# Setup stage: redistribution of the loading DMAs and their waits over the sync, scalar and GpSimd queues, and a later clear of the accumulator tail

A Trainium2 kernel in raw Bass, reviewed for correctness before it was run.

## The reference

~~~python
import numpy as np
import jax
import jax.numpy as jnp
def _softmax(x, axis=-1):
    return jax.nn.softmax(x, axis=axis)
def _gelu(x):
    return jax.nn.gelu(x, approximate=True)
def _silu(x):
    return jax.nn.silu(x)
def _sigmoid(x):
    return jax.nn.sigmoid(x)
def _layernorm(x, axis=-1, eps=1e-05):
    m = jnp.mean(x, axis=axis, keepdims=True)
    v = jnp.var(x, axis=axis, keepdims=True)
    return (x - m) / jnp.sqrt(v + eps)
def _scatter_add(tgt, idx, src, axis=0):
    return tgt.at[idx].add(src)
def _segment_sum(src, seg, n):
    return jax.ops.segment_sum(src, seg, n)
kernel_name = 'mk_gps_d1_gnn_r8_3eda02'
def setup_inputs(seed: int=0):
    np.random.seed(seed)
    _w = jnp.asarray
    def _rec_inputs():
        import jax
        import jax.numpy as jnp
        _gk = jax.random.key(seed)
        x = -0.0003713 + 1 * jax.random.normal(jax.random.fold_in(_gk, 1), (6250, 256), jnp.float32)
        src = jax.random.randint(jax.random.fold_in(_gk, 2), (200000,), 0, 6250, jnp.int32)
        dst = jax.random.randint(jax.random.fold_in(_gk, 3), (200000,), 0, 6250, jnp.int32)
        _o = jnp.argsort(dst, stable=True)
        src = src[_o]
        dst = dst[_o]
        return (x, src, dst)
    x, src, dst = _rec_inputs()
    def _L0_gnn_setup():
        import jax, jax.numpy as jnp
        import numpy as np
        N = 6250
        E = 100000
        H = 8
        C = 32
        HS = H * C
        NEG_SLOPE = 0.2
        EPS = 1e-16
        key = jax.random.key(seed)
        ks = jax.random.split(key, 6)
        x = jax.random.normal(ks[0], (N, HS), dtype=jnp.float32)
        edge_index = jax.random.randint(ks[1], (2, E), 0, N, dtype=jnp.int64)
        W = jax.random.normal(ks[2], (HS, HS), dtype=jnp.float32) * (1.0 / np.sqrt(HS))
        att_src = jax.random.normal(ks[3], (H, C), dtype=jnp.float32) * (1.0 / np.sqrt(C))
        att_dst = jax.random.normal(ks[4], (H, C), dtype=jnp.float32) * (1.0 / np.sqrt(C))
        bias = jax.random.normal(ks[5], (HS,), dtype=jnp.float32) * 0.02
        return {'x': x, 'edge_index': edge_index, 'W': W, 'att_src': att_src, 'att_dst': att_dst, 'bias': bias}
    _L0_gnn_all = _L0_gnn_setup()
    _L0_gnn_in = {k: v for k, v in _L0_gnn_all.items() if k in ('W', 'att_src', 'att_dst', 'bias')}
    del _L0_gnn_all
    def _L0_mix_setup():
        import jax, jax.numpy as jnp
        import numpy as np
        A, Bc, Cc = (0.5, 1.0, 1.0)
        H = 8
        EPS = 1e-12
        def _normalize(t):
            n = jnp.linalg.norm(t, axis=-1, keepdims=True)
            return t / jnp.maximum(n, EPS)
        key = jax.random.key(seed)
        ks = jax.random.split(key, 5)
        B, N, C = (8, 256, 256)
        D = C // H
        x = jax.random.normal(ks[0], (B, N, C), dtype=jnp.float32)
        Wqkv = jax.random.normal(ks[1], (3 * H * D, C), dtype=jnp.float32) * 0.02
        bqkv = jnp.zeros((3 * H * D,), dtype=jnp.float32)
        Wproj = jax.random.normal(ks[2], (C, H * D), dtype=jnp.float32) * 0.02
        bproj = jnp.zeros((C,), dtype=jnp.float32)
        temperature = jnp.ones((1, H, 1, 1), dtype=jnp.float32)
        return {'x': x, 'Wqkv': Wqkv, 'bqkv': bqkv, 'Wproj': Wproj, 'bproj': bproj, 'temperature': temperature}
    _L0_mix_all = _L0_mix_setup()
    _L0_mix_in = {k: v for k, v in _L0_mix_all.items() if k in ('Wqkv', 'bqkv', 'Wproj', 'bproj', 'temperature')}
    del _L0_mix_all
    def _L0_ffn_setup():
        import jax, jax.numpy as jnp
        import numpy as np
        B, S, H, F, E, K = (8, 512, 256, 512, 16, 2)
        EPS = 1e-05
        key = jax.random.key(seed)
        ks = jax.random.split(key, 9)
        sc = 0.02
        return {'x': jax.random.normal(ks[0], (B, S, H), dtype=jnp.float32), 'gate_w': jax.random.normal(ks[1], (H, E), dtype=jnp.float32) * sc, 'gate_b': jnp.zeros((E,), dtype=jnp.float32), 'w1': jax.random.normal(ks[2], (E, H, F), dtype=jnp.float32) * sc, 'b1': jnp.zeros((E, F), dtype=jnp.float32), 'w2': jax.random.normal(ks[3], (E, F, H), dtype=jnp.float32) * sc, 'b2': jnp.zeros((E, H), dtype=jnp.float32), 'gamma': jnp.ones((H,), dtype=jnp.float32), 'beta': jnp.zeros((H,), dtype=jnp.float32)}
    _L0_ffn_all = _L0_ffn_setup()
    _L0_ffn_in = {k: v for k, v in _L0_ffn_all.items() if k in ('gate_w', 'gate_b', 'w1', 'b1', 'w2', 'b2', 'gamma', 'beta')}
    del _L0_ffn_all
    return {'x': x, 'src': src, 'dst': dst, 'L0_gnn_W': _L0_gnn_in['W'], 'L0_gnn_att_src': _L0_gnn_in['att_src'], 'L0_gnn_att_dst': _L0_gnn_in['att_dst'], 'L0_gnn_bias': _L0_gnn_in['bias'], 'L0_mix_Wqkv': _L0_mix_in['Wqkv'], 'L0_mix_bqkv': _L0_mix_in['bqkv'], 'L0_mix_Wproj': _L0_mix_in['Wproj'], 'L0_mix_bproj': _L0_mix_in['bproj'], 'L0_mix_temperature': _L0_mix_in['temperature'], 'L0_ffn_gate_w': _L0_ffn_in['gate_w'], 'L0_ffn_gate_b': _L0_ffn_in['gate_b'], 'L0_ffn_w1': _L0_ffn_in['w1'], 'L0_ffn_b1': _L0_ffn_in['b1'], 'L0_ffn_w2': _L0_ffn_in['w2'], 'L0_ffn_b2': _L0_ffn_in['b2'], 'L0_ffn_gamma': _L0_ffn_in['gamma'], 'L0_ffn_beta': _L0_ffn_in['beta']}
def reference(x, src, dst, L0_gnn_W, L0_gnn_att_src, L0_gnn_att_dst, L0_gnn_bias, L0_mix_Wqkv, L0_mix_bqkv, L0_mix_Wproj, L0_mix_bproj, L0_mix_temperature, L0_ffn_gate_w, L0_ffn_gate_b, L0_ffn_w1, L0_ffn_b1, L0_ffn_w2, L0_ffn_b2, L0_ffn_gamma, L0_ffn_beta):
    import jax
    import jax.numpy as jnp
    def _L0_gnn_ref(x, edge_index, W, att_src, att_dst, bias):
        import jax, jax.numpy as jnp
        import numpy as np
        N = 6250
        E = 100000
        H = 8
        C = 32
        HS = H * C
        NEG_SLOPE = 0.2
        EPS = 1e-16
        src, dst = (edge_index[0], edge_index[1])
        xw = (x @ W).reshape(N, H, C)
        a_src = jnp.einsum('nhc,hc->nh', xw, att_src)
        a_dst = jnp.einsum('nhc,hc->nh', xw, att_dst)
        e = a_src[src] + a_dst[dst]
        e = jax.nn.leaky_relu(e, NEG_SLOPE)
        m = jax.ops.segment_max(e, dst, num_segments=N)
        m = jnp.where(jnp.isfinite(m), m, 0.0)
        ex = jnp.exp(e - m[dst])
        denom = jax.ops.segment_sum(ex, dst, num_segments=N)
        alpha = ex / (denom[dst] + EPS)
        msg = xw[src] * alpha[:, :, None]
        out = jax.ops.segment_sum(msg, dst, num_segments=N)
        out = out.reshape(N, HS) + bias
        return jax.nn.relu(out)
    def _L0_mix_ref(x, Wqkv, bqkv, Wproj, bproj, temperature):
        import jax, jax.numpy as jnp
        import numpy as np
        A, Bc, Cc = (0.5, 1.0, 1.0)
        H = 8
        EPS = 1e-12
        def _normalize(t):
            n = jnp.linalg.norm(t, axis=-1, keepdims=True)
            return t / jnp.maximum(n, EPS)
        B, N, C = x.shape
        D = C // H
        scale = float(D) ** 0.25
        qkv = (x @ Wqkv.T + bqkv).reshape(B, N, 3, H, D)
        qkv = jnp.transpose(qkv, (2, 0, 3, 1, 4))
        q, k, v = (qkv[0], qkv[1], qkv[2])
        q = q * scale
        v1 = jnp.concatenate([jnp.ones((B, H, N, 1), dtype=v.dtype), v], axis=-1)
        qn = _normalize(q) * (scale * temperature)
        kn = _normalize(k) * scale
        vN = v1 / N
        kv_mod = jnp.einsum('bhni,bhnj,bhne->bhije', kn, kn, vN)
        kv = jnp.einsum('bhnd,bhne->bhde', kn, vN)
        vsum = jnp.sum(vN, axis=-2)[:, :, None, :]
        y = A * jnp.einsum('bhni,bhnj,bhije->bhne', qn, qn, kv_mod) + scale ** 2 * Bc * jnp.einsum('bhnd,bhde->bhne', qn, kv) + scale ** 4 * Cc * vsum
        y_norm, y = (y[..., :1], y[..., 1:])
        y = y / y_norm
        out = jnp.transpose(y, (0, 2, 1, 3)).reshape(B, N, H * D)
        return out @ Wproj.T + bproj
    def _L0_ffn_ref(x, gate_w, gate_b, w1, b1, w2, b2, gamma, beta):
        import jax, jax.numpy as jnp
        import numpy as np
        B, S, H, F, E, K = (8, 512, 256, 512, 16, 2)
        EPS = 1e-05
        gate_logits = x @ gate_w + gate_b
        topk_vals, topk_idx = jax.lax.top_k(gate_logits, K)
        topk_w = jax.nn.softmax(topk_vals, axis=-1)
        h = jax.nn.relu(jnp.einsum('bsh,ehf->bsef', x, w1) + b1)
        expert_out = jnp.einsum('bsef,efh->bseh', h, w2) + b2
        sel = jnp.take_along_axis(expert_out, topk_idx[:, :, :, None], axis=2)
        moe = jnp.sum(topk_w[..., None] * sel, axis=2)
        y = x + moe
        mu = jnp.mean(y, axis=-1, keepdims=True)
        var = jnp.var(y, axis=-1, keepdims=True)
        return (y - mu) / jnp.sqrt(var + EPS) * gamma + beta
    edge_index = jnp.stack([src, dst])
    xn = _layernorm(x, axis=-1)
    x = x + _L0_gnn_ref(xn, edge_index, L0_gnn_W, L0_gnn_att_src, L0_gnn_att_dst, L0_gnn_bias) + _L0_mix_ref(xn[None], L0_mix_Wqkv, L0_mix_bqkv, L0_mix_Wproj, L0_mix_bproj, L0_mix_temperature)[0]
    x = x + _L0_ffn_ref(_layernorm(x, axis=-1)[None], L0_ffn_gate_w, L0_ffn_gate_b, L0_ffn_w1, L0_ffn_b1, L0_ffn_w2, L0_ffn_b2, L0_ffn_gamma, L0_ffn_beta)[0]
    return x
_drawn_inputs = setup_inputs
def setup_inputs(seed=0):
    import zlib
    import numpy as np
    out = dict(_drawn_inputs(seed))
    spreads = {'L0_mix_bqkv': (0.0, 0.1),
     'L0_mix_bproj': (0.0, 0.1),
     'L0_mix_temperature': (1.0, 0.6),
     'L0_ffn_gate_b': (0.0, 0.1),
     'L0_ffn_b1': (0.0, 0.714),
     'L0_ffn_b2': (0.0, 0.1),
     'L0_ffn_gamma': (1.0, 0.2),
     'L0_ffn_beta': (0.0, 0.1)}
    factors = {'L0_gnn_bias': 3.544, 'L0_mix_Wqkv': 22.76}
    for name, (base, spread) in spreads.items():
        noise = np.random.default_rng([zlib.crc32(name.encode()), seed]).standard_normal(out[name].shape)
        drawn = base * np.exp(spread * noise) if base else spread * noise
        out[name] = jnp.asarray(drawn.astype(out[name].dtype))
    for name, factor in factors.items():
        out[name] = (out[name] * factor).astype(out[name].dtype)
    return out
~~~

## The kernel before

This version passed the check below.

Parts that the change does not touch are left out, as marked.

~~~python
from contextlib import ExitStack
import concourse.bass as bass
from concourse import mybir
F32 = mybir.dt.float32
BF16 = mybir.dt.bfloat16
I32 = mybir.dt.int32
U32 = mybir.dt.uint32
ALU = mybir.AluOpType
ACT = mybir.ActivationFunctionType
AXX = mybir.AxisListType.X
RMAX = bass.bass_isa.ReduceOp.max
P = 128
N = 6250
E = 200000
D = 256
H = 8
C = D // H
T = 50
NFULL = N // P
NREST = N - NFULL * P
BLOCKS = -(-N // P)
TILES_PER_CHUNK = 4
CHUNK = TILES_PER_CHUNK * P
FILLED = -(-E // CHUNK)
CHUNKS = 392
STEPS = FILLED + BLOCKS - 1
WIDE = TILES_PER_CHUNK * P
NO_DST = -64.0
ROW = D + H
V1 = C + 1
DIAGS = C // 2 + 1
HALF = H // 2
FEAT = (DIAGS - 1) * C
FCH = FEAT // P
WRAP = C + DIAGS - 1
NEXP, FF = 16, 512
SLOT_ROWS = 2 * P
SLOT_TILES = (2 * N - NEXP) // SLOT_ROWS + NEXP
EXP_TILES = -(-N // SLOT_ROWS) + 1
HALF_FROM = (2 * N + NEXP * (P - 1)) // SLOT_ROWS
SPARE = NEXP * EXP_TILES
XROW = D + 2
NP = T * P
WR = 4
YR = 8
assert SLOT_TILES % WR == 0 and HALF_FROM % WR == 0 and HALF_FROM >= 3 * WR
LN_EPS = 1e-5
NORM_EPS = 1e-12
TINY = 1e-37
A_COEF, B_COEF, C_COEF = 0.5, 1.0, 1.0
SCALE = float(C) ** 0.25
SLOPE = 0.2
PAD_DST = 1 << 20
R = 4
EARLY = 3
OCT = 8
GT4 = 4
GW = GT4 * P
GROUPS_Q = -(-T // GT4)
LIST_CHUNKS = 8
LIST_TILES = T - 2
SPAN = 4 * OCT
TQ = (GROUPS_Q + 1) * GT4
SCR = 2
FR = 7
PIECES = ("T0 T1 Q0 Q1 P000 P001 P002 P003 G0 P010 P011 P012 P013 G1 P020 P021 P022 P023 N0 P030 P031 P032 P033 N1 S0 P100 P101 P102 P103 "
          "P110 P111 P112 P113 P120 P121 P122 P123 P130 P131 P132 P133 S1 O0 O1").split()
PAIR_STEPS = (((5, 6), (7, 8), (10, 11), (13, 14)), ((17, 18), (19, 20), (21, 22), (23, 24)))
WEIGH_STEPS = ((7, 9, 12, 15), (19, 21, 23, 25))
# ... lines 70 to 106 left out
def gps_layer(nc, x, src, dst, gnn_W, att_src, att_dst, gnn_bias, Wqkv, bqkv, Wproj, bproj, temperature,
              gate_w, gate_b, w1, b1, w2, b2, gamma, beta, out):
    top = ExitStack()
    def sb(name, shape, dt=F32, ctx=None):
        return (ctx or top).enter_context(nc.sbuf_tensor(name, shape, dt))
    def ps(name, shape, ctx):
        return ctx.enter_context(nc.psum_tensor(name, shape, F32))
    def sem(name, ctx=None):
        return (ctx or top).enter_context(nc.semaphore(name))
    with top:
        node_rows = nc.dram_tensor("node_rows", (T * P, ROW), F32).ap()
        xn_turned = nc.dram_tensor("xn_turned", (TQ * P, D), F32).ap()
        src_lists = nc.dram_tensor("src_lists", (P, CHUNKS, TILES_PER_CHUNK), I32).ap()
        dst_pad = nc.dram_tensor("dst_pad", (CHUNKS, CHUNK), I32).ap()
        dst_bc = nc.dram_tensor("dst_bc", (4 * P, WIDE), BF16).ap()
        slot_x = nc.dram_tensor("slot_x", ((SPARE + 2) * SLOT_ROWS, XROW), F32).ap()
        moe = nc.dram_tensor("moe", (3 * NP + 2 * SLOT_ROWS, D), F32).ap()
        b1_cols = nc.dram_tensor("b1_cols", (NEXP, P, FF // P), F32).ap()
# ... lines 125 to 151 left out
        W_K = D + 2 * H
        HT = FEAT // 2
        GK = HT + 1
        G4 = 4
        SP_ = G4 * P
# ... lines 157 to 162 left out
        TC = TILES_PER_CHUNK
# ... lines 164 to 191 left out
        with ExitStack() as c:
            spare = rows_g[:].rearrange("p r u f -> p (r u f)")
            at_raw = 4 * CHUNKS
            raw = spare[:, at_raw:at_raw + 6 * D].rearrange("p (m f) -> p m f", m=6)
            raw_w = sb("raw_w", [P, 2, D], ctx=c)
            raw_p = sb("raw_p", [P, 2, D], ctx=c)
            gw_t = sb("gw_t", [P, 2, D], ctx=c)
            att_bd = sb("att_bd", [P, 2, 2 * H], ctx=c)
            zrow = sb("zrow", [P, D], ctx=c)
            pad_i = sb("pad_i", [P, CHUNK], I32, ctx=c)
            pad_s = sb("pad_s", [P, CHUNK], I32, ctx=c)
            iota_i = sb("iota_i", [P, P], I32, ctx=c)
            iota_ci = sb("iota_ci", [P, 1], I32, ctx=c)
# ... lines 205 to 207 left out
            once = sb("once", [P, 2 * C], ctx=c)
            fd = sb("fd", [1, CHUNKS], I32, ctx=c)
            fdf = sb("fdf", [1, CHUNKS], ctx=c)
            ci = sb("ci", [1, CHUNKS], I32, ctx=c)
            cf = sb("cf", [1, CHUNKS], ctx=c)
            scol = sb("scol", [P, G4], ctx=c)
            cmp = spare[:, 0:4 * CHUNKS].rearrange("p (g s) -> p g s", g=G4)
            ccol = sb("ccol", [P, G4], ctx=c)
            bcol = sb("bcol", [P, G4], ctx=c)
            b128 = sb("b128", [P, G4], ctx=c)
            cidx = sb("cidx", [P, G4], I32, ctx=c)
            needcol = sb("needcol", [P, G4], ctx=c)
            d_rows = [sb(f"d_rows{i}", [P, CHUNK], I32, ctx=c) for i in range(G4)]
            ident_bf = sb("ident_bf", [P, P], BF16, ctx=c)
            d_bf = [sb(f"d_bf{i}", [P, WIDE], BF16, ctx=c) for i in range(G4)]
# ... lines 223 to 225 left out
            p_d = ps("p_d", [P, 512], c)
            first_in = sem("first_in", c)
            chunk_nr = sem("chunk_nr", c)
            dst_padded = sem("dst_padded", c)
            g_ready = sem("g_ready", c)
            g_spread = sem("g_spread", c)
# ... lines 232 to 239 left out
            pw = ps("s1_pw", [P, 512], c)
            x_zeroed = sem("x_zeroed", c)
            x_in = [sem(f"x_in{i}", c) for i in range(4)]
            x_rest_in = sem("x_rest_in", c)
            w_in = sem("w_in", c)
            b_in = sem("b_in", c)
            att_zeroed = sem("att_zeroed", c)
            att_in = sem("att_in", c)
            pads_set = sem("pads_set", c)
            lists_padded = sem("lists_padded", c)
            scratch_out = sem("scratch_out", c)
            ident_ready = sem("ident_ready", c)
            turned = sem("turned", c)
            copied = sem("copied", c)
            watt_ready = sem("watt_ready", c)
            iotas = sem("iotas", c)
            var_ready = sem("var_ready", c)
            std_ready = sem("std_ready", c)
            sel_built = sem("sel_built", c)
            meet_turned = sem("meet_turned", c)
            block = c.enter_context(nc.Block())
            turns = []
            for kc in range(2):
                for m in range(6):
                    turns.append((raw[:, m, kc * P:(kc + 1) * P],
                                  wq_t[:, kc, m * P:(m + 1) * P] if m < 2 else w_cat[:, kc, W_K + (m - 2) * P:W_K + (m - 1) * P]))
                for m in range(2):
                    turns.append((raw_p[:, m, kc * P:(kc + 1) * P], wp_t[:, kc, m * P:(m + 1) * P]))
                    turns.append((raw_w[:, m, kc * P:(kc + 1) * P], gw_t[:, kc, m * P:(m + 1) * P]))
            @block.sync
            def _(sp):
                full = E // CHUNK
                rest = E - full * CHUNK
                even = full - full % 16
                for lo, hi in ((0, even), (even, full)):
                    sp.dma_start(fd[:, lo:hi], dst[lo * CHUNK:hi * CHUNK].rearrange("(c b) -> c b", b=CHUNK)[:, 0:1].rearrange("c a -> a c"),
                                 allow_slow_non_contiguous=True).then_inc(first_in, 16)
                sp.dma_start(fd[:, full:full + 1], dst[full * CHUNK:full * CHUNK + 1].unsqueeze(0)).then_inc(first_in, 16)
                for lo, hi in ((0, even), (even, full)):
                    sp.dma_start(dst_pad[lo:hi, :], dst[lo * CHUNK:hi * CHUNK].rearrange("(a b) -> a b", b=CHUNK)).then_inc(dst_padded, 16)
                sp.dma_start(dst_pad[full:full + 1, 0:rest], dst[full * CHUNK:E].unsqueeze(0)).then_inc(dst_padded, 16)
                sp.wait_ge(pads_set, 3)
                sp.dma_start(dst_pad[full:full + 1, rest:CHUNK], pad_i[0:1, 0:CHUNK - rest]).then_inc(dst_padded, 16)
                sp.dma_start(dst_pad[full + 1:CHUNKS, :], pad_i[0:CHUNKS - full - 1, :]).then_inc(dst_padded, 16)
                sp.wait_ge(x_zeroed, 1)
                for q in range(4):
                    n = NFULL // 4
                    sp.dma_start(resid[:, q * n:(q + 1) * n, :],
                                 x[q * n * P:(q + 1) * n * P, :].rearrange("(t p) f -> p t f", p=P)).then_inc(x_in[q], 16)
                sp.dma_start(resid[0:NREST, NFULL, :], x[NFULL * P:N, :]).then_inc(x_rest_in, 16)
                u4 = TILES_PER_CHUNK
                last = rest // u4
                sp.dma_start(src_lists[:, full:CHUNKS, :], pad_s[:, 0:(CHUNKS - full) * u4].rearrange("p (a u) -> p a u", u=u4)).then_inc(lists_padded, 16)
                lo = LIST_TILES * LIST_CHUNKS
                tail = src[lo * CHUNK:full * CHUNK].rearrange("(a b) -> a b", b=CHUNK)
                sp.dma_start(src_lists[:, lo:full, :], tail.rearrange("a (p u) -> p a u", u=u4)).then_inc(tail_out, 16)
                for t in range(T, TQ):
                    sp.dma_start(xn_turned[t * P:(t + 1) * P, :], zrow[:]).then_inc(scratch_out, 16)
                sp.wait_ge(copied, len(turns) + 1)
                sp.dma_start(b1_cols.rearrange("e p c -> p e c"), b1_t[:].rearrange("p (e c) -> p e c", e=NEXP)).then_inc(scratch_out, 16)
                for g in range(G4):
                    sp.wait_ge(rows_taken, g + 1)
                    sp.dma_start(dst_bc[g * P:(g + 1) * P, :], d_bf[g][:]).then_inc(scratch_out, 16)
                sp.wait_ge(lists_padded, 16)
                sp.dma_start(src_lists[0:last, full:full + 1, :].rearrange("p a u -> p (a u)"),
                             src[full * CHUNK:E].rearrange("(p u) -> p u", u=u4)).then_inc(tail_out, 16)
                sp.wait_ge(scratch_out, (TQ - T + G4 + 1) * 16)
            @block.gpsimd
            def _(pool):
                pool.memset(ident[:], 0.0)
                pool.memset(ones[:], 1.0)
                pool.memset(valid[:], 1.0)
                pool.iota(iota_i[:], [[1, P]], base=0, channel_multiplier=0)
                pool.iota(iota_ci[:], [[1, 1]], base=0, channel_multiplier=1).then_inc(iotas, 1)
                pool.drain()
                pool.affine_select(out=ident[:], in_=ident[:], compare_op=ALU.not_equal, fill=1.0, base=0,
                                   pattern=[[-1, P]], channel_multiplier=1).then_inc(ident_ready, 1)
                pool.affine_select(out=valid[:], in_=valid[:], compare_op=ALU.is_ge, fill=0.0, base=N - 1,
                                   pattern=[[-P, T]], channel_multiplier=-1)
                for ap, vec, n in ((b_kv, bqkv[D:3 * D], 2 * D), (b_proj, bproj, D), (b_gnn, gnn_bias, D)):
                    pool.dma_start(ap[:], bcast_rows(vec, n)).then_inc(b_in, 16)
                pool.iota(ci[:], [[1, CHUNKS]], base=0, channel_multiplier=0).then_inc(chunk_nr, 1)
                heads = temperature.rearrange("a h b c -> (a h b c)")
                for h in range(H):
                    p0 = (h % HALF) * C
                    pool.dma_start(t_col[p0:p0 + C, h // HALF:h // HALF + 1], heads[h:h + 1].unsqueeze(0).broadcast_to([C, 1])).then_inc(b_in, 16)
                pool.dma_start(bq_col[:], bqkv[0:D].rearrange("(g p) -> p g", p=P), allow_slow_non_contiguous=True).then_inc(b_in, 16)
                pool.memset(acc_flat[:, 2 * H * FEAT:T * ROW], 0.0)
                pool.wait_ge(dst_padded, 5 * 16)
                pool.wait_ge(b_ready, 1)
                for g in range(G4):
                    pool.indirect_dma_start(d_rows[g][:], None, dst_pad, bass.IndirectOffsetOnAxis(ap=cidx[:, g:g + 1], axis=0)).then_inc(rows_in[g], 16)
            @block.vector
            def _(dve):
                dve.memset(resid[:, NFULL:T, :], 0.0).then_inc(x_zeroed, 1)
                dve.memset(att_bd[:], 0.0).then_inc(att_zeroed, 1)
                dve.memset(pad_s[:], 0).then_inc(pads_set, 1)
                for g in range(G4):
                    dve.memset(d_bf[g][:], NO_DST)
                dve.memset(pad_i[:], PAD_DST).then_inc(pads_set, 1)
                dve.memset(zrow[:], 0.0).then_inc(pads_set, 1)
                dve.wait_ge(iotas, 1)
                dve.tensor_copy(iota_row[:], iota_i[:, 0:NEXP])
                dve.tensor_copy(iota_bf[:], iota_i[:])
                dve.tensor_copy(iota_col[:], iota_ci[:])
                dve.tensor_scalar(iota_neg[:], iota_ci[:], -1.0, None, ALU.mult)
                dve.wait_ge(ident_ready, 1)
                dve.tensor_copy(ident_bf[:], ident[:])
                for half in range(2):
# ... lines 349 to 354 left out
                base = once[:, 0:1]
                dve.tensor_tensor(sel_sum[:].rearrange("p (d i) -> p d i", i=C), once[:, 0:C].unsqueeze(1).broadcast_to([P, DIAGS - 1, C]),
                                  bass.AP(base.tensor, base.offset, [[base.ap[0][0], P], [1, DIAGS - 1], [1, C]]), ALU.add).then_inc(sel_built, 1)
                id4 = ident[:].rearrange("p (j a b) -> p j a b", j=HALF, a=2)
# ... lines 359 to 361 left out
                dve.tensor_tensor(meet[:, FCH, :], once[:, 0:C], once[:, DIAGS - 1:DIAGS - 1 + C], ALU.add)
                dve.memset(fd[:, E // CHUNK + 1:CHUNKS], PAD_DST)
                dve.drain()
                dve.wait_ge(first_in, 3 * 16)
                dve.wait_ge(chunk_nr, 1)
                dve.tensor_scalar(fd[:], fd[:], P.bit_length() - 1, None, ALU.arith_shift_right)
                dve.tensor_copy(cf[:], ci[:])
                for g in range(G4):
                    dve.tensor_scalar(scol[:, g:g + 1], iota_col[:], float(g * P), None, ALU.add)
                dve.drain()
                dve.tensor_copy(fdf[:], fd[:])
                dve.drain()
                dve.tensor_tensor(fdf[:], fdf[:], cf[:], ALU.add).then_inc(g_ready, 1)
                dve.wait_ge(g_spread, 1)
                for g in range(G4):
                    dve.tensor_scalar(cmp[:, g, 1:CHUNKS], p_g[:, 1:CHUNKS], scol[:, g:g + 1], None, ALU.is_le)
                dve.drain()
                dve.tensor_reduce(ccol[:], cmp[:, :, 1:CHUNKS], AXX, ALU.add)
                dve.drain()
                dve.tensor_copy(cidx[:], ccol[:])
# ... lines 382 to 420 left out
            def _(pe):
# ... lines 422 to 426 left out
                pe.wait_ge(g_ready, 1)
                pe.matmul(p_g[:, 0:CHUNKS], ones[0:1, :], fdf[:], start=True, stop=True).then_inc(g_spread, 1)
                pe.wait_ge(b_ready, 1)
                for g in range(G4):
                    for bank, at, col in ((p_b, 0, bcol), (p_need, C, needcol)):
                        mm = pe.matmul(bank[at:at + 1, g * P:(g + 1) * P], col[:, g:g + 1], ident[:], start=True, stop=True)
                mm.then_inc(b_turned, 1)
                pe.wait_ge(w_in, 5 * 16)
                for n, (a, _) in enumerate(turns):
                    if n >= 2:
                        pe.wait_ge(copied, n - 1)
                    pe.transpose(pt[n % 2][:, 0:P], a, ident[:]).then_inc(turned, 1)
                n = len(turns)
                pe.wait_ge(copied, n - 1)
                pe.transpose(pt[n % 2][:, 0:NEXP * FF // P], b1_raw[:], ident[0:NEXP * FF // P, 0:NEXP * FF // P]).then_inc(turned, 1)
                pe.wait_ge(copied, n)
                pe.wait_ge(att_in, 2 * H * 16)
                for m in range(2):
                    for kc in range(2):
                        mm = pe.matmul(pw[:, m * 2 * H:(m + 1) * 2 * H], gw_t[:, kc, m * P:(m + 1) * P], att_bd[:, kc, :],
                                       start=(kc == 0), stop=(kc == 1))
                mm.then_inc(watt_ready, 1)
                for g in range(G4):
                    pe.wait_ge(rows_taken, g + 1)
                    wait(pe, lists_ready, g)
                    for u in range(TILES_PER_CHUNK):
                        mm = pe.matmul(p_d[:, u * P:(u + 1) * P], d_bf[g][:, u * P:(u + 1) * P], ident_bf[:], start=True, stop=True)
                    mm.then_inc(rows_turned, 1)
            @block.scalar
            def _(act):
                act.dma_start(raw[:], Wqkv.rearrange("(m p) k -> p m k", p=P)).then_inc(w_in, 16)
                act.dma_start(raw_w[:], gnn_W.rearrange("(m p) k -> p m k", p=P)).then_inc(w_in, 16)
                act.dma_start(raw_p[:], Wproj.rearrange("(m p) k -> p m k", p=P)).then_inc(w_in, 16)
                act.dma_start(b1_raw[:], b1.rearrange("e (c p) -> (e c) p", p=P)).then_inc(w_in, 16)
                act.dma_start(w_cat[:, :, 0:D], gnn_W.rearrange("(c k) n -> k c n", k=P)).then_inc(w_in, 16)
                act.wait_ge(att_zeroed, 1)
                for h in range(H):
                    p0 = (h % 4) * C
                    for k, a in enumerate((att_src, att_dst)):
                        act.dma_start(att_bd[p0:p0 + C, h // 4, k * H + h:k * H + h + 1],
                                      a[h:h + 1, :].rearrange("a c -> c a")).then_inc(att_in, 16)
                for n, (_, b) in enumerate(turns):
                    act.wait_ge(turned, n + 1)
                    act.copy(b, pt[n % 2][:, 0:P]).then_inc(copied, 1)
                n = len(turns)
                act.wait_ge(turned, n + 1)
                act.copy(b1_t[:], pt[n % 2][:, 0:NEXP * FF // P]).then_inc(copied, 1)
                act.wait_ge(watt_ready, 1)
                act.copy(w_cat[:, :, D:D + 2 * H], pw[:, 0:4 * H].rearrange("p (m a) -> p m a", m=2))
                for g in range(G4):
                    act.wait_ge(rows_turned, g + 1)
                    act.copy(dst_t[:, g * P:(g + 1) * P, :].rearrange("p s u -> p u s"), p_d[:].rearrange("p (u s) -> p u s", u=4)).then_inc(lists_ready, 1)
                act.wait_ge(var_ready, 1)
                act.sqrt(rstd[:], rstd[:]).then_inc(std_ready, 1)
        def products(eng, feat, keys, wrapped, u):
            base = wrapped[:, u, 0:1]
            whole = [base.ap[0][0], P]
            return eng.tensor_tensor(feat.rearrange("p (d i) -> p d i", i=C), keys.unsqueeze(1).broadcast_to([P, DIAGS - 1, C]),
                                     bass.AP(base.tensor, base.offset, [whole, [1, DIAGS - 1], [1, C]]), ALU.mult)
        with ExitStack() as c:
            xn = [sb(f"xn{i}", [P, D], ctx=c) for i in range(2)]
            xt = [sb(f"xt{i}", [P, 2, P], ctx=c) for i in range(2)]
            row = [sb(f"row{i}", [P, ROW], ctx=c) for i in range(2)]
            kv = [sb(f"kv{i}", [P, 2 * D], ctx=c) for i in range(2)]
            sq = sb("sq", [P, D], ctx=c)
# ... lines 492 to 495 left out
            kk = [sb(f"kk{i}", [P, H, WRAP], ctx=c) for i in range(2)]
            feat = [acc_flat[:, i * H * FEAT:(i + 1) * H * FEAT].rearrange("p (u f) -> p u f", u=H) for i in range(2)]
            tail1 = [sb(f"ktail{i}", [P, 2, FEAT // 2 + 1], ctx=c) for i in range(2)]
            zeros = sb("zeros", [P, 512], ctx=c)
            gmax = sb("gmax", [P, H], ctx=c)
# ... lines 501 to 517 left out
            KV_UNITS = 5
# ... lines 519 to 545 left out
            def _(act):
# ... lines 547 to 554 left out
                def body(t, s):
                    act.wait_ge(projected, t + 1)
                    wait(act, row_out[s], (t - s) * 8)
                    act.copy(row[s][:], p_row[:, 0:ROW])
                    act.copy(a_s[:, bass.ds(t, 1), :], p_row[:, D:D + H].unsqueeze(1))
                    act.copy(adm[:, bass.ds(t, 1), 0:H], p_row[:, ROW:ROW + H].unsqueeze(1)).then_inc(row_ready, 1)
                    act.wait_ge(kv_taken, t + 1)
                    act.activation(sq[:], kv[s][:, 0:D], ACT.Square).then_inc(squared, 1)
# ... lines 563 to 593 left out
            def _(pe):
# ... lines 595 to 636 left out
                pe.wait_ge(gmax_row_set, 1)
                pe.matmul(p_v[:, 0:H], gmax_row[:], ident[0:H, 0:H], start=True, stop=True).then_inc(gmax_ready, 1)
                pe.wait_ge(sums_ready, 1)
                for g, bank in enumerate((p_row, p_kv)):
# ... lines 641 to 649 left out
                for g in range(2):
                    mm = pe.matmul(p_t[0:C, g * P:(g + 1) * P], meet[:, FCH, :], w_far[:, g, :], start=False, stop=(g == 1), skip_group_check=True)
                mm.then_inc(met, 1)
            @block.vector
            def _(dve):
# ... lines 655 to 669 left out
                def body(t, s):
# ... lines 671 to 689 left out
                    dve.scalar_tensor_tensor(out=kk[s][:, :, 0:C], in0=kv[s][:, 0:D].rearrange("p (h e) -> p h e", h=H), scalar=SCALE,
                                             in1=nrm[:].unsqueeze(2).broadcast_to([P, H, C]), op0=ALU.mult, op1=ALU.mult)
                    if not first:
                        features(t - 1, 1 - s, range(KV_UNITS - 1, KV_UNITS)).then_inc(dve_feats, 1)
# ... lines 694 to 708 left out
                dve.wait_ge(gmax_ready, 1)
                dve.tensor_tensor(shift[:], adm[:, :, 0:H], p_v[:, 0:H].unsqueeze(1).broadcast_to([P, T, H]), ALU.add)
                dve.drain()
                dve.scalar_tensor_tensor(out=adm[:, :, H:2 * H], in0=shift[:], scalar=SLOPE, in1=shift[:], op0=ALU.mult, op1=ALU.max)
# ... lines 713 to 719 left out
                dve.wait_ge(main_turned, 1)
                for g, bank in enumerate((p_row, p_kv)):
                    dve.tensor_scalar(mix_w[:, :, HALF * g:HALF * (g + 1), :], bank[:].rearrange("p (m j e) -> p m j e", m=FCH, j=HALF),
                                      A_COEF, None, ALU.mult)
# ... lines 724 to 728 left out
                    dve.scalar_tensor_tensor(out=w_lin[:, g, :], in0=p_k[:, (2 * g + 1) * P:(2 * g + 2) * P], scalar=SCALE ** 2 * B_COEF,
                                             in1=head_ones[:], op0=ALU.mult, op1=ALU.mult)
                    dve.scalar_tensor_tensor(out=w_gram[:, g, :], in0=tg_sb[g][:, GK:GK + P], scalar=A_COEF, in1=head_ones[:],
                                             op0=ALU.mult, op1=ALU.mult)
                    dve.tensor_scalar(k_col[:, g:g + 1], tg_sb[g][:, GK + P:GK + P + 1], SCALE ** 2 * B_COEF, None, ALU.mult)
                    dve.tensor_scalar(v_col[:, g:g + 1], tg_sb[g][:, HT:HT + 1], SCALE ** 4 * C_COEF, None, ALU.mult)
                for i in range(H // 2, H):
                    dve.memset(feat[0][:, i, :], 0.0)
                dve.wait_ge(met, 1)
                dve.tensor_scalar(mix_w[0:C, 0, :, :], p_t[0:C, 0:H * C].rearrange("p (h e) -> p h e", h=H), -0.25, None, ALU.mult)
            @block.gpsimd
            def _(pool):
                def body(t, s):
                    pool.wait_ge(k_ready, t + 1)
                    wait(pool, summed, t - 1)
                    for u in range(KV_UNITS, H):
                        products(pool, feat[s][:, u, :], kk[s][:, u, 0:C], kk[s], u)
                    tail = tail1[s][:, :, 0:HT].rearrange("p g (a j i) -> p g a j i", j=HALF, a=2)
                    k4 = kk[s][:].rearrange("p (g j) e -> p g j e", g=2)
                    pool.tensor_tensor(tail[:, :, 0, :, :], k4[:, :, :, 0:C], k4[:, :, :, DIAGS - 1:WRAP], ALU.mult)
                    pool.tensor_copy(tail[:, :, 1, :, :], k4[:, :, :, 0:C]).then_inc(pool_feats, 1)
                pairs(pool, T, body)
                for s in range(2):
                    pool.wait_ge(row_out[s], T // 2 * 16)
                pool.wait_ge(idx_in[0], 16)
                for j in range(EARLY):
                    gather(pool, 0, j)
            @block.sync
            def _(sp):
                def body(t, s):
                    sp.wait_ge(xt_ready, t + 1)
                    sp.dma_start(xn_turned[bass.ts(t, P), :], xt[s][:].rearrange("p c r -> p (c r)")).then_inc(xn_out[s], 16)
                    sp.wait_ge(row_ready, t + 1)
                    sp.dma_start(node_rows[bass.ts(t, P), :], row[s][:]).then_inc(row_out[s], 16)
                def with_lists(t, s):
                    body(t, s)
                    sp.dma_start(src_lists[:, bass.ts(t, LIST_CHUNKS), :].rearrange("p a u -> a p u"),
                                 src[bass.ts(t, LIST_CHUNKS * CHUNK)].rearrange("(a p u) -> a p u", p=P, u=TILES_PER_CHUNK)).then_inc(lists_out, 16)
                pairs(sp, LIST_TILES, with_lists)
                for t in range(LIST_TILES, T):
                    body(t, t % 2)
                sp.wait_ge(lists_out, LIST_TILES * 16)
                sp.wait_ge(tail_out, 2 * 16)
# ... lines 772 to 777 left out
        with ExitStack() as c:
            msg = [sb(f"msg{i}", [P, TC, ROW], ctx=c) for i in range(2)]
            apart = [sb(f"apart{i}", [P, TC * P], BF16, ctx=c) for i in range(2)]
            sel = [sb(f"sel{i}", [P, TC, P], ctx=c) for i in range(R)]
# ... lines 782 to 824 left out
            NA, ND, NF = len(by_act), len(by_dve), len(squared)
# ... lines 826 to 879 left out
            def _(act):
# ... lines 881 to 924 left out
                def body(s, k, n, last):
# ... lines 926 to 928 left out
                    wait(act, msg_summed, s - 1)
                    act.activation(msg[j % 2][:, :, D:ROW], lg[j % 2][:], ACT.Exp).then_inc(denom_ready, 1)
                    select_turned(s + 3, (k + 3) // R % 2, (j + 3) % R)
                    if j == 1:
# ... lines 933 to 944 left out
            def _(dve):
                def select(s, j):
                    wait(dve, msg_summed, s - R + 1)
                    d = dst_t[:, bass.ds(s, 1), :].rearrange("p s u -> p (s u)")
                    dve.tensor_tensor(sel[j][:], p_w[:, P:2 * P].unsqueeze(1).broadcast_to([P, TC, P]),
                                      d.unsqueeze(2).broadcast_to([P, TC, P]), ALU.is_equal).then_inc(sel_ready, 1)
                def block_of(s):
                    return dve.value_load(blk_row[0:1, bass.ds(s, 1)], min_val=0, max_val=T - 1)
                def accumulate(s, j, b):
                    a = acc[:, bass.ds(b, 1), :].rearrange("p a f -> p (a f)")
                    dve.wait_ge(msg_summed, s + 1)
                    dve.tensor_tensor(a, a, p_m[j % 2][:, 0:ROW], ALU.add).then_inc(acc_added, 1)
                def add_mix(n, t2):
                    dve.wait_ge(dve_filled, dve_count(n, f"O{t2}"))
# ... lines 959 to 991 left out
                def body(s, k, n, last):
# ... lines 993 to 1016 left out
                    m4 = msg[j % 2][:, :, 0:D].rearrange("p u (h e) -> p u h e", h=H)
                    dve.tensor_tensor(m4, g3[:, :, 0:D].rearrange("p u (h e) -> p u h e", h=H), p_w[:, 0:TC * H].rearrange("p (u h) -> p u h", u=TC).unsqueeze(3).broadcast_to([P, TC, H, C]), ALU.mult).then_inc(msg_ready, 1)
                dve.tensor_copy(p_w[:, P:2 * P], iota_bf[:])
                dve.drain()
# ... lines 1021 to 1028 left out
            def _(pe):
# ... lines 1030 to 1054 left out
                def lengths(n, g):
                    pe.wait_ge(q_squared, n * 2 + g + 1)
                    bank_free(pe, n, f"Q{g}")
                    pe.matmul(bank(f"Q{g}")[:], head_ones[:], r_norm[g][:], start=True, stop=True).then_inc(dve_filled, 1)
                def sum_pairs(n, g, m, half):
                    pe.wait_ge(q_scaled, n * 2 + g + 1)
                    for h in range(2 * half, 2 * half + 2):
                        name = f"P{g}{m}{h}"
                        rows = slice(h * C, (h + 1) * C)
                        bank_free(pe, n, name)
                        pe.matmul(bank(name)[:], sel_sum[rows, m * P:(m + 1) * P], q_t[g][rows, :], start=True, stop=True).then_inc(act_filled, 1)
                def weigh(n, g, m):
                    if m == 0:
                        wait(pe, y_scaled, n * 2 + g)
                    for h in range(HALF):
                        name = f"P{g}{m}{h}"
                        pe.wait_ge(act_freed, act_count(n, name))
                        pe.matmul(p_y[h * C:(h + 1) * C, :], mix_w[:, m, g * HALF + h, :], feat[slot(name)][:], start=(m == 0), stop=False,
                                  skip_group_check=True).then_inc(feat_used, 1)
                def sum_far(n, g):
                    bank_free(pe, n, f"S{g}")
                    pe.matmul(bank(f"S{g}")[:], sel_far[:], q_t[g][:], start=True, stop=True).then_inc(act_filled, 1)
                def weigh_rest(n, g):
                    pe.wait_ge(act_freed, act_count(n, f"S{g}"))
                    pe.matmul(p_y[:], w_far[:, g, :], feat[slot(f"S{g}")][:], start=False, stop=False, skip_group_check=True).then_inc(feat_used, 1)
                    pe.matmul(p_y[:], w_lin[:, g, :], q_t[g][:], start=False, stop=True, skip_group_check=True).then_inc(y_summed, 1)
                def gram(n, g):
                    pe.wait_ge(q_scaled, n * 2 + g + 1)
                    bank_free(pe, n, f"G{g}")
                    pe.matmul(bank(f"G{g}")[:], w_gram[:, g, :], q_t[g][:], start=True, stop=True).then_inc(dve_filled, 1)
                def norm(n, g):
                    pe.wait_ge(dve_freed, dve_count(n, f"G{g}"))
                    bank_free(pe, n, f"N{g}")
                    pe.matmul(bank(f"N{g}")[:], head_ones[:], q_gram[g][:], start=True, stop=True).then_inc(act_filled, 1)
                def project(n, t2):
                    pe.wait_ge(y_scaled, n * 2 + 2)
# ... lines 1091 to 1132 left out
        SPANS = ((0, 4), (4, 10), (10, 20), (20, 30), (30, 40), (40, T))
        PHASES, TP = len(SPANS), 10
# ... lines 1135 to 1144 left out
        with ExitStack() as c:
# ... lines 1146 to 1213 left out
            PC = TP * NEXP
            PARTS = [[(lo, hi)] if hi - lo < 5 else [(lo, (lo + hi) // 2), ((lo + hi) // 2, hi)] for lo, hi in SPANS]
# ... lines 1216 to 1230 left out
            def _(dve):
# ... lines 1232 to 1252 left out
                def norm(ph):
# ... lines 1254 to 1258 left out
                    dve.tensor_copy(acc[:, span, D:D + 1], own_i[:, span].unsqueeze(2))
                def invert(lo, hi):
                    w = acc[:, lo:hi, D:ROW]
                    dve.tensor_scalar(w, w, TINY, None, ALU.max)
# ... lines 1263 to 1272 left out
                dve.wait_ge(own_set, 1)
                dve.tensor_copy(zpad[:, :, D:D + 1], zpad_i[:].unsqueeze(2)).then_inc(zpad_set, 1)
                dve.memset(keep[:], 1.0)
                dve.memset(toe[:], 0.0)
# ... lines 1277 to 1292 left out
                def choose(ph):
                    lo, hi = SPANS[ph]
                    span, n = slice(lo, hi), hi - lo
                    dve.wait_ge(logits, hi // 2)
                    dve.tensor_tensor(lgt[:, span, :], p_l[ph % 2][:, 0:n * NEXP].rearrange("p (t e) -> p t e", e=NEXP),
                                      gb[:].unsqueeze(1).broadcast_to([P, n, NEXP]), ALU.add).then_inc(logits_taken, 1)
                    dve.drain()
                    for t in range(lo, hi):
# ... lines 1301 to 1313 left out
                    dve.drain()
                    dve.tensor_tensor(cnt[:, 0:n, :], cnt[:, 0:n, :], valid[:, span].unsqueeze(2).broadcast_to([P, n, NEXP]), ALU.mult).then_inc(cnt_ready, 1)
                def place(ph):
                    lo, hi = SPANS[ph]
# ... lines 1318 to 1402 left out
            def _(act):
# ... lines 1404 to 1409 left out
                for ph, (lo, hi) in enumerate(SPANS):
                    act.wait_ge(var_ready, ph + 1)
                    act.sqrt(rs[:, lo:hi], rs[:, lo:hi]).then_inc(std_ready, 1)
                    act.wait_ge(shift_ready, ph + 1)
                    for u in range(lo // 2, hi // 2):
# ... lines 1415 to 1425 left out
            def _(pe):
# ... lines 1427 to 1445 left out
                def rank(ph):
# ... lines 1447 to 1451 left out
                    pe.matmul(p_r[ph % 2][:, 0:m], tri[:], c2, start=True, stop=True)
                    pe.matmul(p_r[ph % 2][:, PC:PC + m], ones[:], c2, start=True, stop=True).then_inc(ranked, 1)
                pe.wait_ge(w_in, 64)
                for u in range(T // 2):
# ... lines 1456 to 1465 left out
                for k in range(2):
                    pe.matmul(p_e[0:1, k * P:(k + 1) * P], ecol[:, k:k + 1], ident[:], start=True, stop=True)
                pe.matmul(p_e[:, 2 * P:3 * P], ones[:], spread_e[:], start=True, stop=True).then_inc(erow_in_psum, 1)
            @block.gpsimd
            def _(pool):
# ... lines 1471 to 1481 left out
        with ExitStack() as c:
            KF = FF // P
            HALVES = SLOT_ROWS // P
            BETA_TILES = 5
            BETA_GROUPS = T // BETA_TILES
# ... lines 1487 to 1657 left out
        with ExitStack() as c:
# ... lines 1659 to 1664 left out
            SUMS, DIAG, LEAD = 4, 5, 3
# ... lines 1666 to 1775 left out
_INS = ['x', 'src', 'dst', 'L0_gnn_W', 'L0_gnn_att_src', 'L0_gnn_att_dst', 'L0_gnn_bias', 'L0_mix_Wqkv',
        'L0_mix_bqkv', 'L0_mix_Wproj', 'L0_mix_bproj', 'L0_mix_temperature', 'L0_ffn_gate_w', 'L0_ffn_gate_b',
        'L0_ffn_w1', 'L0_ffn_b1', 'L0_ffn_w2', 'L0_ffn_b2', 'L0_ffn_gamma', 'L0_ffn_beta']
_OUTS = [((N, D), 'float32')]
def kernel(**inputs):
# ... lines 1781 to 1786 left out
    for name in _INS:
        a = _np.ascontiguousarray(inputs[name])
        arrays[f"in_{name}_dram"] = a
        args.append(nc.dram_tensor(f"in_{name}_dram", a.shape, _mybir.dt.from_np(a.dtype), kind="ExternalInput").ap())
    for i, (shape, dtype) in enumerate(_OUTS):
        args.append(nc.dram_tensor(f"out_{i}_dram", shape, _mybir.dt.from_np(_np.dtype(dtype)), kind="ExternalOutput").ap())
# ... lines 1793 to 1796 left out
~~~

## The change

The change shortens the setup stage by letting the large loads of `x` start at once on the sync queue. The first-destination and padded-destination loads move to the scalar queue, ahead of the weights, and the sixteen small attention-vector loads move to GpSimd. The wait for the zeroed last tiles of `resid` is placed just before the one load that needs it. The clear of the upper part of `acc_flat` moves to the start of the next stage's GpSimd program, where it no longer delays setup.

~~~diff
--- before.py
+++ after.py
@@ -269,24 +269,13 @@
             @block.sync
             def _(sp):
                 full = E // CHUNK
                 rest = E - full * CHUNK
-                even = full - full % 16
-                for lo, hi in ((0, even), (even, full)):
-                    sp.dma_start(fd[:, lo:hi], dst[lo * CHUNK:hi * CHUNK].rearrange("(c b) -> c b", b=CHUNK)[:, 0:1].rearrange("c a -> a c"),
-                                 allow_slow_non_contiguous=True).then_inc(first_in, 16)
-                sp.dma_start(fd[:, full:full + 1], dst[full * CHUNK:full * CHUNK + 1].unsqueeze(0)).then_inc(first_in, 16)
-                for lo, hi in ((0, even), (even, full)):
-                    sp.dma_start(dst_pad[lo:hi, :], dst[lo * CHUNK:hi * CHUNK].rearrange("(a b) -> a b", b=CHUNK)).then_inc(dst_padded, 16)
-                sp.dma_start(dst_pad[full:full + 1, 0:rest], dst[full * CHUNK:E].unsqueeze(0)).then_inc(dst_padded, 16)
-                sp.wait_ge(pads_set, 3)
-                sp.dma_start(dst_pad[full:full + 1, rest:CHUNK], pad_i[0:1, 0:CHUNK - rest]).then_inc(dst_padded, 16)
-                sp.dma_start(dst_pad[full + 1:CHUNKS, :], pad_i[0:CHUNKS - full - 1, :]).then_inc(dst_padded, 16)
-                sp.wait_ge(x_zeroed, 1)
                 for q in range(4):
                     n = NFULL // 4
                     sp.dma_start(resid[:, q * n:(q + 1) * n, :],
                                  x[q * n * P:(q + 1) * n * P, :].rearrange("(t p) f -> p t f", p=P)).then_inc(x_in[q], 16)
+                sp.wait_ge(x_zeroed, 1)
                 sp.dma_start(resid[0:NREST, NFULL, :], x[NFULL * P:N, :]).then_inc(x_rest_in, 16)
                 u4 = TILES_PER_CHUNK
                 last = rest // u4
                 sp.dma_start(src_lists[:, full:CHUNKS, :], pad_s[:, 0:(CHUNKS - full) * u4].rearrange("p (a u) -> p a u", u=u4)).then_inc(lists_padded, 16)
@@ -323,9 +312,14 @@
                 for h in range(H):
                     p0 = (h % HALF) * C
                     pool.dma_start(t_col[p0:p0 + C, h // HALF:h // HALF + 1], heads[h:h + 1].unsqueeze(0).broadcast_to([C, 1])).then_inc(b_in, 16)
                 pool.dma_start(bq_col[:], bqkv[0:D].rearrange("(g p) -> p g", p=P), allow_slow_non_contiguous=True).then_inc(b_in, 16)
-                pool.memset(acc_flat[:, 2 * H * FEAT:T * ROW], 0.0)
+                pool.wait_ge(att_zeroed, 1)
+                for h in range(H):
+                    p0 = (h % 4) * C
+                    for k, a in enumerate((att_src, att_dst)):
+                        pool.dma_start(att_bd[p0:p0 + C, h // 4, k * H + h:k * H + h + 1],
+                                      a[h:h + 1, :].rearrange("a c -> c a")).then_inc(att_in, 16)
                 pool.wait_ge(dst_padded, 5 * 16)
                 pool.wait_ge(b_ready, 1)
                 for g in range(G4):
                     pool.indirect_dma_start(d_rows[g][:], None, dst_pad, bass.IndirectOffsetOnAxis(ap=cidx[:, g:g + 1], axis=0)).then_inc(rows_in[g], 16)
@@ -453,19 +447,26 @@
                         mm = pe.matmul(p_d[:, u * P:(u + 1) * P], d_bf[g][:, u * P:(u + 1) * P], ident_bf[:], start=True, stop=True)
                     mm.then_inc(rows_turned, 1)
             @block.scalar
             def _(act):
+                full = E // CHUNK
+                rest = E - full * CHUNK
+                even = full - full % 16
+                for lo, hi in ((0, even), (even, full)):
+                    act.dma_start(fd[:, lo:hi], dst[lo * CHUNK:hi * CHUNK].rearrange("(c b) -> c b", b=CHUNK)[:, 0:1].rearrange("c a -> a c"),
+                                 allow_slow_non_contiguous=True).then_inc(first_in, 16)
+                act.dma_start(fd[:, full:full + 1], dst[full * CHUNK:full * CHUNK + 1].unsqueeze(0)).then_inc(first_in, 16)
+                for lo, hi in ((0, even), (even, full)):
+                    act.dma_start(dst_pad[lo:hi, :], dst[lo * CHUNK:hi * CHUNK].rearrange("(a b) -> a b", b=CHUNK)).then_inc(dst_padded, 16)
+                act.dma_start(dst_pad[full:full + 1, 0:rest], dst[full * CHUNK:E].unsqueeze(0)).then_inc(dst_padded, 16)
                 act.dma_start(raw[:], Wqkv.rearrange("(m p) k -> p m k", p=P)).then_inc(w_in, 16)
                 act.dma_start(raw_w[:], gnn_W.rearrange("(m p) k -> p m k", p=P)).then_inc(w_in, 16)
                 act.dma_start(raw_p[:], Wproj.rearrange("(m p) k -> p m k", p=P)).then_inc(w_in, 16)
                 act.dma_start(b1_raw[:], b1.rearrange("e (c p) -> (e c) p", p=P)).then_inc(w_in, 16)
                 act.dma_start(w_cat[:, :, 0:D], gnn_W.rearrange("(c k) n -> k c n", k=P)).then_inc(w_in, 16)
-                act.wait_ge(att_zeroed, 1)
-                for h in range(H):
-                    p0 = (h % 4) * C
-                    for k, a in enumerate((att_src, att_dst)):
-                        act.dma_start(att_bd[p0:p0 + C, h // 4, k * H + h:k * H + h + 1],
-                                      a[h:h + 1, :].rearrange("a c -> c a")).then_inc(att_in, 16)
+                act.wait_ge(pads_set, 3)
+                act.dma_start(dst_pad[full:full + 1, rest:CHUNK], pad_i[0:1, 0:CHUNK - rest]).then_inc(dst_padded, 16)
+                act.dma_start(dst_pad[full + 1:CHUNKS, :], pad_i[0:CHUNKS - full - 1, :]).then_inc(dst_padded, 16)
                 for n, (_, b) in enumerate(turns):
                     act.wait_ge(turned, n + 1)
                     act.copy(b, pt[n % 2][:, 0:P]).then_inc(copied, 1)
                 n = len(turns)
@@ -746,8 +747,9 @@
                     tail = tail1[s][:, :, 0:HT].rearrange("p g (a j i) -> p g a j i", j=HALF, a=2)
                     k4 = kk[s][:].rearrange("p (g j) e -> p g j e", g=2)
                     pool.tensor_tensor(tail[:, :, 0, :, :], k4[:, :, :, 0:C], k4[:, :, :, DIAGS - 1:WRAP], ALU.mult)
                     pool.tensor_copy(tail[:, :, 1, :, :], k4[:, :, :, 0:C]).then_inc(pool_feats, 1)
+                pool.memset(acc_flat[:, 2 * H * FEAT:T * ROW], 0.0)
                 pairs(pool, T, body)
                 for s in range(2):
                     pool.wait_ge(row_out[s], T // 2 * 16)
                 pool.wait_ge(idx_in[0], 16)
~~~

## The check

The check is the build for the chip, then a run in the instruction-level simulator with its race detector on. The run must end, and the outputs must be finite and agree with the reference within bounds. The ways it can end:

A. it passes
B. a data race: two accesses to the same memory (SBUF, PSUM or DRAM) that nothing orders, a PSUM bank conflict among them
C. a semaphore race: a wait that different increments can meet, or an increment or clear that is not ordered with a wait and can change what the wait sees
D. deadlock or hang: instructions wait on each other for ever, whether the build finds the cycle, the simulator stops, or the run times out
E. NaN or inf turns up in an output or on the way
F. wrong values: finite, but they differ from the reference by more than the check allows
G. a read of memory that was never written or still holds another tile's data, or an access out of bounds
H. the build refuses the kernel: no space, an operand or instruction that the hardware rules do not allow, or a check of the builder such as low-precision accumulation
I. the chip stops the program with an error

## The review, before the run

**Pad buffers read by the sync queue: least trusted.** The old sync program ran `sp.wait_ge(pads_set, 3)` before any DMA that reads a buffer filled by VectorE. VectorE increments `pads_set` after the memsets of `pad_s`, `pad_i` and `zrow`. The wait now stands on the scalar queue, in front of the two DMAs that read `pad_i`.

Two sync reads stayed behind:
- `sp.dma_start(src_lists[:, full:CHUNKS, :], pad_s[:, 0:(CHUNKS - full) * u4]...)` reads `pad_s[:, 0:8]` (full = 390, CHUNKS = 392).
- `sp.dma_start(xn_turned[t * P:(t + 1) * P, :], zrow[:])` runs for t = 50..55, six DMAs.

The only wait left in front of them is `sp.wait_ge(x_zeroed, 1)`. That increment is on VectorE's first instruction, `dve.memset(resid[:, NFULL:T, :], 0.0)`. The later VectorE instructions are:
- the `att_bd` memset;
- the `pad_s` memset (512 int32);
- four `d_bf` memsets;
- the `pad_i` memset;
- the `zrow` memset.

So `x_zeroed` = 1 says nothing about `pad_s` or `zrow`.

The later sync waits do not help. `copied` does follow the scalar queue's `pads_set` wait, but `sp.wait_ge(copied, len(turns) + 1)` comes after both groups of reads in program order. `lists_padded` is raised by the `pad_s` DMA itself. The sync program is shown whole and has no other wait in front of these reads.

By time, `pad_s` is finished about 0.7 µs after `x_zeroed`: some 100 ns for `att_bd`, then 512 elements at 0.96 GHz. `zrow` comes several memsets later. Sync has only a few issues to make before the reads. The queued `x` loads may delay the actual transfers, but that is luck and not an order. A happens-before detector judges VectorE's write against the DMA read by order, not by time. If the read does win, unwritten bytes go into `src_lists` and `xn_turned`.

**`resid`.** The four `x_in` loads write tiles 0..47 (n = 12 each) and the memset writes 48..49, so they are disjoint. The tile-48 load still follows `x_zeroed`. Safe.

**`fd` and `first_in`.** Three DMAs on scalar give 48, and VectorE waits `3 * 16`. VectorE's memset covers column 391 only, while the DMAs cover 0..390. Safe.

**`dst_pad` and `dst_padded`.** Three loads plus two pads give 80, and GpSimd waits `5 * 16`. Row 390 is split at `rest` = 320, so the regions are disjoint. The pads read `pad_i` after `act.wait_ge(pads_set, 3)`. Safe.

**`att_bd` and `att_in`.** GpSimd waits `att_zeroed` before 16 DMAs, which give 256. PE waits `2 * H * 16` = 256. The access patterns are the ones scalar used. They are plain fp32 copies, legal on the GpSimd queue. Safe.

**Deadlock.** Scalar waits on `pads_set`, and VectorE reaches all three increments before its first wait. Scalar issues the `fd` loads and weights before that wait. GpSimd's new wait on `att_zeroed` is met by VectorE's second instruction. No cycle.

**`acc_flat` tail.** The memset covers 8192..13199. `feat[0]` and `feat[1]` end at 2·8·512 = 8192, so they are disjoint. In the old version these zeros survived the second stage, so nothing else there writes them. The accumulation comes in a later block. Safe as far as shown.

**Build and numerics.** `full` and `rest` are defined in both programs, and `even` is used only on scalar. No tile, bank or arithmetic changes.

Chances: A 4%, B 81%, C 1%, D 1%, E 4%, F 1%, G 7%, H 1%, I 0%.

Forecast: B.

## The result

The version failed with a data race.

~~~text
RaceCondition: Single-core race (core 0)
READ(pad_s) without proper synchronization with prior op WRITE(pad_s) which is DVE instruction #3, but this READ is only synchronized with DVE instructions through #1. The current op is SDMA packets on HWDGE queue of SP (qSPDynamicHW) engines 0,1,2,3,4,5,6,7,8,9,10,11,12,13,14,15 (#5 on engine 0).
Prior Instruction I-139 : DVE Memset out=[dt.int32@pad_s_set:[[512, 128], [1, 512]]] mode=Const constant=0  update:S[pads_set]++1
Current Instruction I-58 :  SP DMACopy out=[dt.int32@src_lists_set+1560:[[1568, 128], [1, 8]]] in=[dt.int32@pad_s_set:[[512, 128], [1, 8]]] queue=qSPDynamicHW mode=Copy oob_is_err=True cce_op=AluOpType.bypass single_packet=False ant_dge_precooked=True  update:S[lists_padded]+=16
~~~

## The repair

A later version passed the same check. Against the failing version:

~~~diff
--- before.py
+++ after.py
@@ -269,18 +269,19 @@
             @block.sync
             def _(sp):
                 full = E // CHUNK
                 rest = E - full * CHUNK
                 for q in range(4):
                     n = NFULL // 4
                     sp.dma_start(resid[:, q * n:(q + 1) * n, :],
                                  x[q * n * P:(q + 1) * n * P, :].rearrange("(t p) f -> p t f", p=P)).then_inc(x_in[q], 16)
                 sp.wait_ge(x_zeroed, 1)
+                sp.wait_ge(pads_set, 3)
                 sp.dma_start(resid[0:NREST, NFULL, :], x[NFULL * P:N, :]).then_inc(x_rest_in, 16)
                 u4 = TILES_PER_CHUNK
                 last = rest // u4
                 sp.dma_start(src_lists[:, full:CHUNKS, :], pad_s[:, 0:(CHUNKS - full) * u4].rearrange("p (a u) -> p a u", u=u4)).then_inc(lists_padded, 16)
                 lo = LIST_TILES * LIST_CHUNKS
                 tail = src[lo * CHUNK:full * CHUNK].rearrange("(a b) -> a b", b=CHUNK)
                 sp.dma_start(src_lists[:, lo:full, :], tail.rearrange("a (p u) -> p a u", u=u4)).then_inc(tail_out, 16)
                 for t in range(T, TQ):
                     sp.dma_start(xn_turned[t * P:(t + 1) * P, :], zrow[:]).then_inc(scratch_out, 16)
~~~

## Why

**The fault.** Before the change, the sync program ran `sp.wait_ge(pads_set, 3)` in front of the two DMAs that pad `dst_pad` from `pad_i`. That wait also covered everything later in the same program. The change moved the `pad_i` DMAs to the scalar queue and took the wait along as `act.wait_ge(pads_set, 3)`. Two other sync reads, of buffers whose memsets raise `pads_set`, stayed behind:

- `sp.dma_start(src_lists[:, full:CHUNKS, :], pad_s[:, 0:(CHUNKS - full) * u4]...)`
- `sp.dma_start(xn_turned[t * P:(t + 1) * P, :], zrow[:])`, for t = 50 to 55

A wait on the scalar queue does not by itself hold back the sync queue.

**How the message arises.** VectorE's program begins with these instructions:

1. the memset of `resid[:, NFULL:T, :]`, which raises `x_zeroed`
2. the memset of `att_bd`, which raises `att_zeroed`
3. the memset of `pad_s`, which raises `pads_set`

Four `d_bf` memsets follow, then `pad_i` and `zrow`, which bring `pads_set` to 3.

The sync program's only wait before the `pad_s` read is `sp.wait_ge(x_zeroed, 1)`, which reaches instruction 1. The tool says the same. The write is "DVE instruction #3", and the read is "only synchronized with DVE instructions through #1". The access patterns identify the DMA. The output offset 1560 is 390 × 4, column `full` of `src_lists`. The input is 8 elements of `pad_s` per partition, which is (392 − 390) × 4.

**The second read.** By the code, the `zrow` DMAs have the same defect. `zrow` is filled after `pad_s`, and `sp.wait_ge(copied, len(turns) + 1)` stands after those DMAs. The report names only `pad_s`, so no run shows the `zrow` race reported.

**The repair.** It adds one line, `sp.wait_ge(pads_set, 3)`, straight after `sp.wait_ge(x_zeroed, 1)`. The count 3 needs all three increments, so the sync sequencer issues neither the `pad_s` nor the `zrow` DMAs until `pad_s`, `pad_i` and `zrow` are filled. This is a real order between writer and reader, so it cures the race and does not merely silence the check.

It cannot deadlock. VectorE reaches all three increments before its first wait, `dve.wait_ge(iotas, 1)`. Two queues may wait on the same value, since nothing in this block's printed code clears the semaphore.

The wait stands after the four large `x` loads, so their early start is kept. The `x_rest_in` load is now also behind it, though it does not need it.

**What had no part.** The repaired version passes with every other move still in place. These include the `fd` and `dst_pad` loads on scalar, the `att_bd` loads on GpSimd, and the later memset of `acc_flat`. None of them needed a fix.

**Not settled.** The report prints no times for the two accesses. It calls the memset the prior instruction, but its complaint is only of missing order.

## On a chip

It could do harm: the Trainium skill's architecture overview says the engines run in parallel and that unsynchronised access to the same memory is a real hazard, and nothing in the printed sync program holds these reads until `pad_s` or `zrow` is filled. A DMA that won the race would put stale bytes into the padding of `src_lists` or the last tiles of `xn_turned`. How often that would happen behind the queued `x` loads is shown nowhere.

## The review in hindsight

The review was right in both letter and place. The deciding step was to ask which reads on the sync queue had relied on the moved wait, and then to list VectorE's instructions in order. That showed that `x_zeroed` covers only the first of them. It also ruled out `copied` as a substitute by its place in program order, and `lists_padded` because the `pad_s` DMA itself raises it. Its time estimate was kept apart from the question of order, which matches what the tool objected to. It named the `zrow` reads as well; the report stops at `pad_s`, but the repair's count of 3 covers both. No real flaw shows: none of the places it closed as safe needed a fix in the version that passed.

## What to carry to other kernels

When a wait moves to another queue along with the DMAs that plainly need it, list every later instruction on the old queue and find which of them lived on that wait. By itself a wait orders only the queue that executes it. For each access that stays, take the waits still in front of it and count which of the other engine's instructions their values cover; an increment on the first memset says nothing about the third. A single wait with a count of 3 may be guarding several buffers, so check each one.
